# A change to a kernel

A Trainium2 kernel in Tile. Each change is traced through the code before it is run; then its result is given, and at the end why.

## The inputs

The reference program's inputs, by name, type and shape:

~~~text
x: float32 [4, 256, 256]
ctx_512: float32 [4, 256, 64]
g_xattn: float32 [2]
g_ffn: float32 [2]
L0_xattn_W_k: float32 [64, 64]
L0_xattn_b_k: float32 [64]
L0_xattn_ln_gamma: float32 [256]
L0_xattn_ln_beta: float32 [256]
L0_ffn_router_w: float32 [8, 256]
L0_ffn_gate_w: float32 [8, 688, 256]
L0_ffn_up_w: float32 [8, 688, 256]
L0_ffn_down_w: float32 [8, 256, 688]
L1_xattn_W: float32 [1, 128]
L1_xattn_b: float32 [1]
L1_ffn_gate_w: float32 [15, 256]
L1_ffn_w1: float32 [15, 176, 256]
L1_ffn_w2: float32 [15, 256, 176]
L1_ffn_w3: float32 [15, 176, 256]
L1_ffn_sw1: float32 [176, 256]
L1_ffn_sw2: float32 [256, 176]
L1_ffn_sw3: float32 [176, 256]
~~~

## The kernel

This version passes the check below. Parts that the changes do not touch are left out, as marked.

~~~python
from contextlib import ExitStack
from itertools import islice
import concourse.bass as bass
import concourse.tile as tile
from concourse import mybir
from concourse.masks import make_identity
from concourse._compat import with_exitstack
F32 = mybir.dt.float32
BF16 = mybir.dt.bfloat16
F16 = mybir.dt.float16
I32 = mybir.dt.int32
U32 = mybir.dt.uint32
AF = mybir.ActivationFunctionType
ALU = mybir.AluOpType
AX = mybir.AxisListType
ENG = mybir.EngineType
P = 128
REM = 48
OFF = 64
CW = OFF + REM
HALF = (P - 1) / 2
ROUND = 1.5 * P * 2**23
TIE = 15 * P
SYNC = mybir.DependencyInfo(mybir.DependencyClass.Sync, mybir.DependencyReason.DATA)
# ... lines 25 to 45 left out
):
    nc = tc.nc
    B, S, H = x.shape
    D = ctxT.shape[0]
    T = B * S
    NT = T // P
    NH = 2
    TH = NT // NH
    HW = TH * P
    NHC = H // P
    NJ = S // P
    P_ASEM = 0.6
    E0, E1 = rw0.shape[2], rw1.shape[2]
    EM = max(E0, E1)
    NSM = max(-(-E * (A + C) // P) for E, (A, C) in ((E0, ROOM0), (E1, ROOM1)))
    const = ctx.enter_context(tc.tile_pool(name="const", bufs=1))
    wpool = ctx.enter_context(tc.tile_pool(name="w", bufs=1))
    rows_in = ctx.enter_context(tc.tile_pool(name="rows", bufs=1))
    small = ctx.enter_context(tc.tile_pool(name="small", bufs=2))
    dram = ctx.enter_context(tc.tile_pool(name="scratch", bufs=1, space=bass.MemoryType.DRAM))
    psum = ctx.enter_context(tc.tile_pool(name="psum", bufs=2, space=bass.MemoryType.PSUM))
    def mm_tile(name):
        return psum.tile([P, 512], F32, tag="mm", name=name, bufs=4)
    def tp_tile(name):
        return psum.tile([P, 512], F32, tag="tp", name=name, bufs=2)
    xs, xb = [], []
    for b in range(B):
        xt = const.tile([P, NJ, H], F32, tag=f"x{b}", name=f"x{b}")
        nc.sync.dma_start(out=xt, in_=x[b].rearrange("(p i) h -> p i h", i=NJ))
        xb.append(xt)
        xs += [xt[:, i, :] for i in range(NJ)]
    def weights(gu, dn, layout, name):
        cols, chunks = gu.shape[-1], dn.shape[2]
        size = {"g": 2 * NHC * cols, "d": chunks * H}
        out = {}
        for region, held in layout:
            wt = wpool.tile([P, sum(size[k] for k, _ in held)], F32, tag=region, name=f"{name}_{region}")
            at = 0
            for k, r in held:
                v = wt[:, at : at + size[k]]
                at += size[k]
                if k == "g":
                    nc.sync.dma_start(out=v, in_=gu[r].rearrange("p s c f -> p (s c f)"))
                    out[k, r] = v.rearrange("p (s c f) -> p s c f", s=2, c=NHC)
                else:
                    nc.sync.dma_start(out=v, in_=dn[r].rearrange("p n h -> p (n h)"))
                    out[k, r] = v.rearrange("p (n h) -> p n h", n=chunks)
        return out, (chunks - 1) // 2
    w0 = weights(gu0, dn0, [(f"{side}{r}", [(side, r)]) for r in range(E0 // 2) for side in "gd"], "w0")
    g_sb = const.tile([P, 4], F32, tag="gates", name="g_sb")
    rw0_sb = const.tile([P, NHC, E0], F32, tag="rw0", name="rw0_sb")
    rw1_sb = const.tile([P, NHC, E1], F32, tag="rw1", name="rw1_sb")
    ident = const.tile([P, P], F32, tag="ident", name="ident")
    make_identity(nc, ident)
    eps_x = const.tile([P, 1], F32, tag="eps_x", name="eps_x")
    nc.vector.memset(eps_x, 1e-5)
    rev = const.tile([P, EM], F32, tag="rev", name="rev")
    nc.gpsimd.iota(rev, pattern=[[-1, EM]], base=EM, channel_multiplier=0, allow_small_or_imprecise_dtypes=True)
    ones = const.tile([P, P], BF16, tag="ones", name="ones")
    nc.gpsimd.memset(ones, 1.0)
    before = const.tile([P, P], BF16, tag="before", name="before")
    nc.gpsimd.affine_select(
        out=before, in_=ones, pattern=[[1, P]], compare_op=ALU.is_gt, fill=0.0, base=0, channel_multiplier=-1
    )
    iota = const.tile([P, P], F16, tag="iota", name="iota")
    nc.gpsimd.iota(iota, pattern=[[1, P]], base=0, channel_multiplier=0, allow_small_or_imprecise_dtypes=True)
    thr = const.tile([P, NSM], F32, tag="thr", name="thr")
    nc.gpsimd.iota(thr, pattern=[[P, NSM]], base=0, channel_multiplier=0, allow_small_or_imprecise_dtypes=True)
    nth = const.tile([P, 2, NT], F32, tag="nth", name="nth")
# ... lines 115 to 122 left out
    for E, (A, C) in ((E0, ROOM0), (E1, ROOM1)):
        first = const.tile([P, E], F32, tag=f"first{E}", name=f"first{E}")
        nc.gpsimd.iota(first, pattern=[[A, E]], base=0, channel_multiplier=0, allow_small_or_imprecise_dtypes=True)
        extra = const.tile([P, E], F32, tag=f"extra{E}", name=f"extra{E}")
        nc.gpsimd.iota(
            extra, pattern=[[C - A, E]], base=E * A - A, channel_multiplier=0, allow_small_or_imprecise_dtypes=True
        )
        nc.gpsimd.tensor_scalar(first, first, HALF, None, ALU.subtract)
        places.append((first, extra))
    sigs = []
    xns = [dram.tile([T, H], F32, name=f"xn{n}") for n in range(2)]
    ys = [dram.tile([2 * T, H], F32, name=f"y{n}") for n in range(2)]
    tg = const.tile([P, 4], F32, tag="tg", name="tg")
    tg_x0, tg_x1, tg_f0, tg_f1 = (tg[:, n : n + 1] for n in range(4))
    c_sig = const.tile([P, 1], F32, tag="c_sig", name="c_sig")
    c_adj = const.tile([P, 1], F32, tag="c_adj", name="c_adj")
    def pair(q):
        return slice(2 * q, 2 * q + 2)
    def attend(xn, xnT, rw_sb, E, held):
        cT = held.tile([D + 1, T], F32, tag="cT", name="cT")
        nc.gpsimd.memset(cT[D : D + 1, :], 1.0)
        wk_sb = held.tile([D + 1, D], F32, tag="wk", name="wk_sb")
        nc.scalar.dma_start(out=g_sb, in_=gates.partition_broadcast(P))
        nc.scalar.dma_start(out=wk_sb, in_=wk)
        for h in range(2):
            nc.scalar.dma_start(out=cT[0:D, bass.ts(h, T // 2)], in_=ctxT[:, bass.ts(h, T // 2)])
        stack = ExitStack()
        work = stack.enter_context(tc.tile_pool(name="attn", bufs=2))
        gam = work.tile([P, S], F32, tag="gam", name="gam", bufs=1)
        nc.scalar.dma_start(out=gam, in_=gamma.partition_broadcast(P))
        bet = work.tile([P, S], F32, tag="bet", name="bet", bufs=1)
        nc.scalar.dma_start(out=bet, in_=beta.partition_broadcast(P))
        nc.scalar.dma_start(out=rw0_sb, in_=rw0)
        wij_sb = held.tile([D, 2], F32, tag="wij", name="wij_sb")
        nc.scalar.dma_start(out=wij_sb, in_=w_ij)
        bij_sb = held.tile([P, 1], F32, tag="bij", name="bij_sb")
        nc.scalar.dma_start(out=bij_sb, in_=b_ij.partition_broadcast(P))
        nc.scalar.dma_start(out=rw1_sb, in_=rw1)
        nc.scalar.activation(tg, g_sb, AF.Tanh)
        nc.scalar.preload_act_table_set("natural_log_exp_and_others")
        nc.gpsimd.tensor_scalar(gam, gam, -1.0, None, ALU.mult)
        nc.gpsimd.tensor_scalar(bet, bet, -1.0, None, ALU.mult)
        mx = work.tile([P, NT, 2], F32, tag="mx", name="mx", bufs=1)
        ex = work.tile([P, NT], F32, tag="ex", name="ex", bufs=1)
        ssq = work.tile([P, NT], F32, tag="ssq", name="ssq", bufs=1)
        rs = work.tile([P, NT], F32, tag="rs", name="rs", bufs=1)
        low = work.tile([P, NT], F32, tag="low", name="low", bufs=1)
        den = work.tile([P, NT], F32, tag="aden", name="aden", bufs=1)
        my = work.tile([P, NT, 2], F32, tag="my", name="my", bufs=1)
        ry = work.tile([P, NT], F32, tag="ry", name="ry", bufs=1)
        by = work.tile([P, NT], F32, tag="by", name="by", bufs=1)
        kvc = work.tile([D, T], F32, tag="kvc", name="kvc", bufs=1)
        lp = psum.tile([P, H], F32, tag="y", name="lp")
        kps, tps, xTs, grams, scores, zs = {}, {}, {}, {}, {}, {}
        def stats(src, to):
            st = small.tile([P, 6], F32, tag="st", name="st", bufs=4)
            n = src.shape[0]
            nc.vector.bn_stats(st[:n], src)
            nc.vector.bn_aggr(to, st[:n])
        def x_stats(b):
            for t in (2 * b, 2 * b + 1):
                stats(xs[t], mx[:, t, :])
            nc.gpsimd.tensor_scalar(
                ex[:, pair(b)], mx[:, pair(b), 1], 1e-6 * S, 1e-6 * S * 1e-5, ALU.mult, ALU.add
            )
        def flip(src, b, to):
            to[b] = tp_tile("tp")
            for k in range(2):
                for c in range(NHC):
                    nc.tensor.transpose(to[b][:, (c * 2 + k) * P : (c * 2 + k + 1) * P], src(k, c), ident)
        def flip_x(b):
            flip(lambda k, c: xs[2 * b + k][:, bass.ts(c, P)], b, tps)
        def lay_x(b):
            xTs[b] = work.tile([P, NHC, 2 * P], F32, tag="xT", name="xT")
            nc.scalar.copy(xTs[b].rearrange("p c t -> p (c t)"), tps.pop(b))
        def keys(h):
            kps[h] = mm_tile("kp")
            nc.tensor.matmul(kps[h][:D, :], lhsT=wk_sb, rhs=cT[:, bass.ts(h, 2 * S)], start=True, stop=True)
        def center(b):
            kp = kps[b // 2][:D, b % 2 * S : (b % 2 + 1) * S]
            mk = small.tile([D, 2], F32, tag="mk", name="mk", bufs=2)
            stats(kp, mk)
            nc.vector.tensor_scalar(kvc[:, bass.ts(b, S)], kp, mk[:, 0:1], None, ALU.subtract)
        def gram(b):
            tps[b, "g"] = tp_tile("gram")
            k = kvc[:, bass.ts(b, S)]
            for c in range(NHC):
                nc.tensor.matmul(
                    tps[b, "g"][:, bass.ts(c, S)], lhsT=k[:, bass.ts(c, P)], rhs=k, start=True, stop=True
                )
        def lay_gram(b):
            grams[b] = work.tile([P, NHC, S], F32, tag="gram", name="gram")
            nc.scalar.copy(grams[b].rearrange("p c t -> p (c t)"), tps.pop((b, "g")))
        def score(b):
            for k in range(2):
                s = mm_tile("score")[:, :S]
                scores[2 * b + k] = s
                for c in range(NHC):
                    nc.tensor.matmul(
                        s, lhsT=xTs[b][:, c, bass.ts(k, P)], rhs=grams[b][:, c, :], start=(c == 0), stop=(c == NHC - 1)
                    )
        def square(b):
            for t in (2 * b, 2 * b + 1):
                junk = work.tile([P, S], BF16, tag="junk", name="junk", bufs=1)
                nc.scalar.activation(
                    junk, scores[t], AF.Square, scale=float(S) ** -0.5, accum_out=ssq[:, t : t + 1]
                )
        def root(b, v, to):
            y = small.tile([P, 2], F32, tag="nr_y", name="nr_y", bufs=3)
            nc.scalar.activation(y, v, AF.Ln)
            nc.scalar.activation(y, y, AF.Exp, scale=-0.5)
            q = small.tile([P, 2], F32, tag="nr_q", name="nr_q", bufs=3)
            nc.gpsimd.tensor_tensor(q, y, y, ALU.mult)
            nc.gpsimd.tensor_tensor(q, q, v, ALU.mult)
            nc.gpsimd.tensor_scalar(q, q, -0.5, 1.5, ALU.mult, ALU.add)
            nc.gpsimd.tensor_tensor(to[:, pair(b)], y, q, ALU.mult)
        def scale_s(b):
            v = small.tile([P, 2], F32, tag="nr_v", name="nr_v", bufs=3)
            nc.gpsimd.tensor_tensor(v, ssq[:, pair(b)], ex[:, pair(b)], ALU.add)
            root(b, v, rs)
        def scaled(b):
            for t in (2 * b, 2 * b + 1):
                zs[t] = work.tile([P, S], F32, tag="z", name="z", bufs=4)
                nc.vector.scalar_tensor_tensor(zs[t], scores.pop(t), rs[:, t : t + 1], gam, ALU.mult, ALU.mult)
                nc.vector.tensor_tensor_reduce(
                    zs[t], zs[t], bet, 1.0, 3e38, ALU.add, ALU.min, low[:, t : t + 1]
                )
        def expo(b):
            for t in (2 * b, 2 * b + 1):
                nc.scalar.activation(
                    zs[t], zs[t], AF.Exp, bias=low[:, t : t + 1], scale=-1.0, accum_out=den[:, t : t + 1]
                )
        def attended(b):
            rd = small.tile([P, 2], F32, tag="rd", name="rd", bufs=2)
            nc.vector.reciprocal(rd, den[:, pair(b)])
            nc.vector.tensor_scalar(rd, rd, tg_x0, None, ALU.mult)
            for k, t in enumerate((2 * b, 2 * b + 1)):
                nc.vector.scalar_tensor_tensor(xs[t], zs.pop(t), rd[:, k : k + 1], xs[t], ALU.mult, ALU.add)
        def y_stats(b):
            for t in (2 * b, 2 * b + 1):
                stats(xs[t], my[:, t, :])
        def scale_y(b):
            v = small.tile([P, 2], F32, tag="nr_v", name="nr_v", bufs=3)
            nc.gpsimd.tensor_scalar(v, my[:, pair(b), 1], 1e-5, None, ALU.add)
            root(b, v, ry)
            nc.gpsimd.tensor_tensor(by[:, pair(b)], my[:, pair(b), 0], ry[:, pair(b)], ALU.mult)
            nc.gpsimd.tensor_scalar(by[:, pair(b)], by[:, pair(b)], -1.0, None, ALU.mult)
        def normal(b):
            for t in (2 * b, 2 * b + 1):
                if t == NT - 1:
                    nc.vector.tensor_scalar(
                        xn[:, t, :], xs[t], ry[:, t : t + 1], by[:, t : t + 1], ALU.mult, ALU.add
                    )
                else:
                    nc.scalar.activation(
                        xn[:, t, :], xs[t], AF.Identity, bias=by[:, t : t + 1], scale=ry[:, t : t + 1]
                    )
                keep(0, xn, t)
        def flip_y(b):
            flip(lambda k, c: xn[:, 2 * b + k, bass.ts(c, P)], b, tps)
        def lay_y(b):
            tv = tps.pop(b).rearrange("p (c t) -> p c t", c=NHC)
            dst = xnT[:, :, b * 2 * P : (b + 1) * 2 * P]
            if b == B - 1:
                nc.scalar.copy(dst[:, 0], tv[:, 0])
                nc.vector.tensor_copy(dst[:, 1], tv[:, 1])
            else:
                nc.vector.tensor_copy(dst, tv)
        def choose(b):
            logits_of(b, lp, xnT, rw_sb, E)
        for f, a in (
            (flip_x, 0), (lay_x, 0), (x_stats, 0), (keys, 0), (flip_x, 1), (lay_x, 1), (center, 0), (center, 1),
            (keys, 1), (x_stats, 1), (gram, 0), (lay_gram, 0), (gram, 1), (lay_gram, 1), (center, 2), (center, 3),
            (score, 0), (square, 0), (scale_s, 0), (x_stats, 2), (score, 1), (square, 1), (scale_s, 1),
            (x_stats, 3), (flip_x, 2), (lay_x, 2), (gram, 2), (lay_gram, 2),
            (scaled, 0), (expo, 0), (score, 2), (scaled, 1), (square, 2), (scale_s, 2),
            (flip_x, 3), (expo, 1), (lay_x, 3), (gram, 3), (lay_gram, 3),
            (attended, 0), (y_stats, 0), (score, 3), (scaled, 2), (square, 3), (scale_s, 3), (scale_y, 0), (normal, 0),
            (expo, 2), (attended, 1), (y_stats, 1), (flip_y, 0), (lay_y, 0), (choose, 0),
            (scaled, 3), (scale_y, 1), (normal, 1), (expo, 3), (attended, 2), (y_stats, 2),
            (flip_y, 1), (lay_y, 1), (choose, 1), (scale_y, 2), (normal, 2),
            (attended, 3), (y_stats, 3), (scale_y, 3), (flip_y, 2), (lay_y, 2), (normal, 3), (flip_y, 3),
            (choose, 2), (lay_y, 3), (choose, 3),
        ):
            f(a)
        stack.close()
        si_p = {}
        def own_scores():
            nc.vector.tensor_scalar(c_sig, tg_x1, P_ASEM, None, ALU.mult)
            nc.vector.tensor_scalar(c_adj, tg_x1, 1.0 - P_ASEM, None, ALU.mult)
            si_p[0] = mm_tile("si_p")
            for t in range(NT):
                nc.tensor.matmul(
                    si_p[0][:, t : t + 1],
                    lhsT=cT[0:D, t // NJ * S + t % NJ : (t // NJ + 1) * S : NJ],
                    rhs=wij_sb[:, 0:1],
                    start=True,
                    stop=True,
                )
        def sigmoids():
            si = held.tile([P, NT], F32, tag="si", name="si")
            nc.vector.tensor_scalar(si, si_p[0][:, :NT], bij_sb, None, ALU.add)
            wj_bc = held.tile([D, P], F32, tag="wj_bc", name="wj_bc")
            nc.vector.tensor_copy(wj_bc, wij_sb[:, 1:2].to_broadcast([D, P]))
            for h in range(2):
                sj = mm_tile("sj")
                nc.tensor.matmul(sj, lhsT=wj_bc, rhs=cT[0:D, bass.ts(h, 2 * S)], start=True, stop=True)
                for k in range(2 * NJ):
                    t = h * 2 * NJ + k
                    sg = const.tile([P, S], F32, tag=f"sig{t}", name=f"sig{t}")
# ... lines 333 to 335 left out
    def bc(v, E):
        return v.unsqueeze(2).to_broadcast([P, NT, E])
    def first_max(v, E, oh, work):
        m = small.tile([P, NT], F32, tag="m", name="m", bufs=2)
        nc.vector.tensor_reduce(m, v, AX.X, ALU.max)
        nc.vector.tensor_tensor(oh, v, bc(m, E), ALU.is_equal)
        sc = work.tile([P, NT, E], F32, tag="sc", name="sc")
        nc.vector.tensor_tensor(
            sc, oh, rev[:, :E].unsqueeze(1).to_broadcast([P, NT, E]), ALU.mult
        )
        ms = work.tile([P, NT], F32, tag="ms", name="ms")
        nc.vector.tensor_reduce(ms, sc, AX.X, ALU.max)
        nc.vector.tensor_tensor(oh, sc, bc(ms, E), ALU.is_equal)
        return m
    def top2(lg, E, oh, work):
        m1 = first_max(lg, E, oh[:, 0], work)
        rest = work.tile([P, NT, E], F32, tag="rest", name="rest")
        nc.vector.scalar_tensor_tensor(rest, oh[:, 0], -1e30, lg, ALU.mult, ALU.add)
        return m1, first_max(rest, E, oh[:, 1], work)
    def top2_distinct(lp, E, oh, both, work):
        m1 = small.tile([P, NT], F32, tag="m1", name="m1", bufs=2)
        nc.vector.tensor_reduce(m1, lp, AX.X, ALU.max)
        nc.vector.tensor_tensor(oh[:, 0], lp, bc(m1, E), ALU.is_equal)
        rest = work.tile([P, NT, E], F32, tag="rest", name="rest")
        nc.vector.scalar_tensor_tensor(rest, oh[:, 0], -1e30, lp, ALU.mult, ALU.add)
        m2 = small.tile([P, NT], F32, tag="m2", name="m2", bufs=2)
        nc.vector.tensor_reduce(m2, rest, AX.X, ALU.max)
        nc.vector.tensor_tensor(both, lp, bc(m2, E), ALU.is_ge)
        return m1, m2, lambda: nc.vector.tensor_tensor(oh[:, 1], rest, bc(m2, E), ALU.is_equal)
    def weigh0(lg, m1, m2, pk, work):
        d = work.tile([P, NT], F32, tag="d0", name="d0")
        e2 = work.tile([P, NT], F32, tag="e2", name="e2")
        den = work.tile([P, NT], F32, tag="den0", name="den0")
        def exps():
            nc.vector.tensor_tensor(d, m2, m1, ALU.subtract)
            nc.scalar.activation(e2, d, AF.Exp)
        def shares():
            nc.vector.tensor_scalar(den, e2, 1.0, None, ALU.add)
            nc.vector.reciprocal(den, den)
            nc.vector.tensor_scalar(pk[:, 0, :], den, tg_f0, None, ALU.mult)
            nc.vector.tensor_tensor(pk[:, 1, :], e2, pk[:, 0, :], ALU.mult)
        return [exps, shares]
    def weigh1(lg, m1, m2, pk, work):
        E = E1
        d = work.tile([P, NT], F32, tag="d1", name="d1")
        pr = work.tile([P, NT, E], F32, tag="pr", name="pr")
        e2 = work.tile([P, NT], F32, tag="e21", name="e21")
        den = work.tile([P, NT], F32, tag="den1", name="den1")
        def exps():
            nc.vector.tensor_tensor(lg, lg, bc(m1, E), ALU.subtract)
            nc.vector.tensor_tensor(d, m2, m1, ALU.subtract)
            nc.scalar.activation(pr, lg, AF.Exp)
            nc.scalar.activation(e2, d, AF.Exp)
        def shares():
            nc.vector.tensor_reduce(den, pr, AX.X, ALU.add)
            nc.vector.reciprocal(den, den)
            nc.vector.tensor_scalar(pk[:, 0, :], den, tg_f1, None, ALU.mult)
            nc.vector.tensor_tensor(pk[:, 1, :], e2, pk[:, 0, :], ALU.mult)
        return [exps, shares]
    def dispatch(lp, oh, n, E, A, C, NS, idx_in, idx_out, most, work, fill):
        both = work.tile([P, NT + 1, E], BF16, tag="both", name="both")
# ... lines 397 to 413 left out
        excess = work.tile([1, 2], F32, tag="excess", name="excess")
        odd = work.tile([1, E], F32, tag="odd", name="odd")
# ... lines 416 to 421 left out
        row = work.tile([P, NT, E], F32, tag="row", name="row")
        nc.vector.tensor_tensor(row, rank, first, ALU.add)
        far = work.tile([P, NT, E], F32, tag="far", name="far")
        nc.vector.scalar_tensor_tensor(far, rank, float(A), extra, ALU.is_ge, ALU.mult)
        nc.vector.tensor_tensor(row, row, far, ALU.add)
        own = work.tile([P, 2, NT, E], F32, tag="own", name="own")
        nc.vector.tensor_tensor(own, oh, row.unsqueeze(1).to_broadcast([P, 2, NT, E]), ALU.mult)
        dest = work.tile([P, 2 * NT], F32, tag="dest", name="dest")
        nc.vector.tensor_reduce(dest, own.rearrange("p k t e -> p (k t) e"), AX.X, ALU.add)
        sf = work.tile([P, 2 * NT], F32, tag="sf", name="sf")
        nc.vector.tensor_scalar(sf, dest, ROUND, ROUND, ALU.add, ALU.subtract)
        jf = work.tile([P, 2 * NT], F32, tag="jf", name="jf")
        nc.vector.scalar_tensor_tensor(jf, dest, HALF, sf, ALU.add, ALU.subtract)
        mark = work.tile([P, 2 * NT, NS], F16, tag="mark", name="mark")
# ... lines 436 to 445 left out
        for m in range(2 * NT):
            am = work.tile([P, P], F16, tag="am", name="am", bufs=6)
# ... lines 448 to 454 left out
    def gate_up_steps(x, w, e, nf, a, work):
# ... lines 456 to 458 left out
        def sl_tile():
            return work.tile([P, n], F32, tag=f"sl{n}", name="sl")
        def whole(f):
            col = CW + (j * nf + f) * P
            ps = []
            for side in range(2):
                pt = mm_tile("gu")[:, :n]
                for c in range(NHC):
                    nc.tensor.matmul(
                        pt, lhsT=g[:, side, c, col : col + P], rhs=x[:, c, :], start=(c == 0), stop=(c == NHC - 1)
                    )
                ps.append(pt)
            kept[f] = sl_tile(), ps[1]
            nc.scalar.activation(kept[f][0], ps[0], AF.Silu)
        def whole_product(f):
            sl, up = kept.pop(f)
            nc.vector.tensor_tensor(a[:, f, :], sl, up, ALU.mult)
# ... lines 476 to 490 left out
        def rest_product():
            sl, pt = kept.pop(nf)
            r = slice(j * OFF, j * OFF + REM)
            nc.vector.tensor_tensor(a[r, nf, :], sl[:REM], pt[OFF : OFF + REM, :n], ALU.mult)
        steps = [(lambda f=f: whole(f), lambda f=f: whole_product(f)) for f in range(nf)]
        return steps + [(rest, rest_product)]
    def gate_up(x, w, e, nf, a, work, between=lambda: None):
        for mm, product in gate_up_steps(x, w, e, nf, a, work):
            mm()
            product()
            between()
    def down(y, parts, w, nf):
        whole = len(parts) == 1
        at = 0
        places_in_y = []
        for _, _, cols in parts:
# ... lines 507 to 520 left out
    def y_tile():
        return psum.tile([P, H], F32, tag="y", name="y")
    def sorted_picks(n, w, nf, E, A, C, NS, idx_in, idx_out, meanwhile):
        G = P // C
        scatters = []
        straight = G == 2
        with tc.tile_pool(name=f"slots{n}", bufs=2, reuse_waits="tile") as work:
            acts = [work.tile([P, nf + 1, A + C], F32, tag=f"a{k}", name=f"a{k}", bufs=1) for k in range(4 if straight else 2)]
            tails = None
            if not straight:
                tails = work.tile([P, nf + 1, P], F32, tag="tails", name="tails", bufs=1)
            def gathered(s):
                xg = rows_in.tile([P, H], F32, tag="xg", name="xg", bufs=5)
                nc.gpsimd.indirect_dma_start(
                    out=xg,
                    out_offset=None,
                    in_=xns[n],
                    in_offset=bass.IndirectOffsetOnAxis(ap=idx_in[:, s : s + 1].bitcast(U32), axis=0),
                )
                return xg
            def turned(xg):
                tp = tp_tile("tpx")
                for c in range(NHC):
                    nc.tensor.transpose(tp[:, bass.ts(c, P)], xg[:, bass.ts(c, P)], ident)
                return tp[:, : NHC * P].rearrange("p (c t) -> p c t", c=NHC)
            def returned(s, y, rows):
                yo = work.tile([P, H], F32, tag="yo", name="yo", bufs=5 if straight else 3)
# ... lines 548 to 559 left out
            def fetch(e):
                if e % G == 0:
                    rows_of[e, "tail"] = gathered(E * A // P + e // G)
                for b in range(A // P):
                    rows_of[e, b] = gathered(e * A // P + b)
            def load_steps(e):
                def shared_slot():
                    tp = turned(rows_of.pop((e, "tail")))
                    for q in range(min(G, E - e)):
                        xe[e + q] = work.tile([P, NHC, A + C], F32, tag="xe", name="xe", bufs=G + 2)
                        nc.vector.tensor_copy(xe[e + q][:, :, A:], tp[:, :, q * C : (q + 1) * C])
                def own_slot(b):
                    nc.vector.tensor_copy(xe[e][:, :, b * P : (b + 1) * P], turned(rows_of.pop((e, b))))
                steps = [shared_slot] if e % G == 0 else []
                return steps + [lambda b=b: own_slot(b) for b in range(A // P)]
# ... lines 575 to 628 left out
    def all_rows(n, w, nf, E, oh):
        with tc.tile_pool(name=f"dense{n}", bufs=2) as work:
            xn = work.tile([P, NT, H], F32, tag="xn", name="xn_d", bufs=1)
            nc.gpsimd.dma_start(out=xn, in_=xns[n].rearrange("(p t) h -> p t h", t=NT))
            acc = work.tile([P, NT, 2, H], F32, tag="acc", name="acc", bufs=1)
            nc.vector.memset(acc, 0.0)
            acts = [work.tile([P, nf + 1, 256], F32, tag=f"a{k}", name="a_d", bufs=1) for k in range(2)]
            for a in acts:
                nc.vector.memset(a[:, nf, :], 0.0)
            for h in range(T // 256):
                xnT = work.tile([P, NHC, 256], F32, tag="xnT", name="xnT_d", bufs=1)
# ... lines 640 to 658 left out
    def returns(n, scatters, work, bufs):
        tiles = []
        yv = ys[n].rearrange("(p t k) h -> t p k h", t=NT, k=2)
        for t in range(NT):
            yt = work.tile([P, 2, H], F32, tag="yt", name="yt", bufs=bufs)
            ld = (nc.sync, nc.scalar)[t % 2].dma_start(out=yt, in_=yv[t])
            for sc in scatters:
                tc.add_manual_dep(ld.ins, sc.ins.name, SYNC, reason="its rows may come from any slot")
            tiles.append(yt)
        return tiles
    def logits_of(q, lp, xnT, rw_sb, E):
        for t in (2 * q, 2 * q + 1):
            for c in range(NHC):
                nc.tensor.matmul(
                    lp[:, t * E : (t + 1) * E],
                    lhsT=xnT[:, c, bass.ts(t, P)],
                    rhs=rw_sb[:, c, :],
                    start=(c == 0),
                    stop=(c == NHC - 1),
                )
    def keep(n, xn, t):
        nc.sync.dma_start(out=xns[n].rearrange("(p t) h -> t p h", t=NT)[t], in_=xn[:, t, :])
    def diagonals(pk, dg):
        def one(t, k):
            nc.scalar.activation(dg[:, k, t, :], ident, AF.Copy, scale=pk[:, k, t : t + 1])
        return [lambda t=t, k=k: one(t, k) for t in range(NT) for k in range(2)]
    def mix(scatters, dg, xn, xnT, rw_sb, E, work, mw):
        yts = returns(0, scatters, mw, NT)
        mv = work.tile([P, NT, 2], F32, tag="mv_x", name="mv_x")
        sd = work.tile([P, NT], F32, tag="sd_x", name="sd_x")
        r = work.tile([P, NT], F32, tag="r_x", name="r_x")
        s = work.tile([P, NT], F32, tag="s_x", name="s_x")
        mz = work.tile([P, NT, 2], F32, tag="mv_z", name="mv_z")
        sz = work.tile([P, NT], F32, tag="sd_z", name="sd_z")
        rz = work.tile([P, NT], F32, tag="r_z", name="r_z")
        bz = work.tile([P, NT], F32, tag="b_z", name="b_z")
        lp = psum.tile([P, H], F32, tag="y", name="lp")
        sums, turned = {}, {}
        def add(t):
            sums[t] = mm_tile("sum")[:, :H]
            for k, (lhsT, rhs) in enumerate(
                ((ident, xs[t]), (dg[:, 0, t, :], yts[t][:, 0, :]), (dg[:, 1, t, :], yts[t][:, 1, :]))
            ):
                nc.tensor.matmul(sums[t], lhsT=lhsT, rhs=rhs, start=(k == 0), stop=(k == 2))
        def stats(src, to, t):
            st = work.tile([P, 6], F32, tag="st", name="st_m", bufs=4)
            nc.vector.bn_stats(st, src)
            nc.vector.bn_aggr(to[:, t, :], st)
        def dev_x(q):
            nc.scalar.activation(sd[:, pair(q)], mv[:, pair(q), 1], AF.Sqrt, bias=eps_x)
        def scale_x(q):
            nc.vector.reciprocal(r[:, pair(q)], sd[:, pair(q)])
            nc.vector.tensor_scalar(s[:, pair(q)], r[:, pair(q)], c_adj, 1.0, ALU.mult, ALU.add)
        def mixed(t):
            nc.vector.scalar_tensor_tensor(xs[t], sums[t], s[:, t : t + 1], sigs[t], ALU.mult, ALU.add)
        def dev_z(q):
            nc.scalar.activation(sz[:, pair(q)], mz[:, pair(q), 1], AF.Sqrt, bias=eps_x)
        def scale_z(q):
            nc.vector.reciprocal(rz[:, pair(q)], sz[:, pair(q)])
            nc.vector.scalar_tensor_tensor(
                bz[:, pair(q)], mz[:, pair(q), 0], -1.0, rz[:, pair(q)], ALU.mult, ALU.mult
            )
        def normal(t):
            if t == NT - 1:
                nc.vector.tensor_scalar(
                    xn[:, t, :], xs[t], mz[:, t, 0:1], rz[:, t : t + 1], ALU.subtract, ALU.mult
                )
            else:
                nc.scalar.activation(
                    xn[:, t, :], xs[t], AF.Identity, bias=bz[:, t : t + 1], scale=rz[:, t : t + 1]
                )
            keep(1, xn, t)
        def turn(q):
            turned[q] = tp_tile("tpm")
            for k in range(2):
                for c in range(NHC):
                    nc.tensor.transpose(
                        turned[q][:, (c * 2 + k) * P : (c * 2 + k + 1) * P], xn[:, 2 * q + k, bass.ts(c, P)], ident
                    )
        def lay(q):
            tv = turned.pop(q).rearrange("p (c t) -> p c t", c=NHC)
            dst = xnT[:, :, q * 2 * P : (q + 1) * 2 * P]
            if q == NT // 2 - 1:
                nc.scalar.copy(dst[:, 0], tv[:, 0])
                nc.vector.tensor_copy(dst[:, 1], tv[:, 1])
            elif q == NT // 2 - 2:
                nc.vector.tensor_copy(dst, tv)
            else:
                nc.scalar.copy(dst, tv)
        def choose(q):
            logits_of(q, lp, xnT, rw_sb, E)
        def sx(t):
            stats(sums[t], mv, t)
        def sz_(t):
            stats(xs[t], mz, t)
        for f, a in (
            (add, 0), (add, 1), (add, 2), (add, 3),
            (sx, 0), (sx, 1), (dev_x, 0), (sx, 2), (scale_x, 0), (mixed, 0), (mixed, 1), (add, 4), (add, 5),
            (sx, 3), (dev_x, 1), (sz_, 0), (sz_, 1), (dev_z, 0), (scale_x, 1), (mixed, 2), (mixed, 3),
            (add, 6), (add, 7), (scale_z, 0), (normal, 0), (normal, 1),
            (sx, 4), (sx, 5), (dev_x, 2), (sz_, 2), (sz_, 3), (dev_z, 1), (turn, 0), (lay, 0), (choose, 0),
            (scale_x, 2), (mixed, 4), (mixed, 5), (scale_z, 1), (normal, 2), (normal, 3),
            (sx, 6), (sx, 7), (dev_x, 3), (sz_, 4), (sz_, 5), (dev_z, 2), (turn, 1), (lay, 1), (choose, 1),
            (scale_x, 3), (mixed, 6), (mixed, 7), (scale_z, 2), (normal, 4), (normal, 5),
            (sz_, 6), (sz_, 7), (dev_z, 3), (turn, 2), (scale_z, 3), (normal, 6), (normal, 7), (lay, 2),
# ... lines 764 to 766 left out
        def last_term():
            b = work.tile([P, NT], F32, tag="b_x", name="b_x")
            nc.vector.scalar_tensor_tensor(b, mv[:, :, 0], -1.0, r, ALU.mult, ALU.mult)
            nc.vector.tensor_scalar(b, b, c_adj, None, ALU.mult)
            for t in range(NT):
                nc.scalar.activation(xs[t], xs[t], AF.Identity, bias=b[:, t : t + 1])
        return lp, last_term, [[], [], []]
    def experts(n, w, E, room, rw_sb, weigh, before_it, shared=None):
        w, nf = w
        A, C = room
        NS = -(-E * (A + C) // P)
        pk = small.tile([P, 2, NT], F32, tag="pk", name=f"pk{n}", bufs=1)
        oh = small.tile([P, 2, NT, E], F32, tag=f"oh{n}", name=f"oh{n}", bufs=1)
        idx_in = small.tile([P, NSM], I32, tag="idx_in", name="idx_in", bufs=1)
        idx_out = small.tile([P, NSM], I32, tag="idx_out", name="idx_out", bufs=1)
        most = small.tile([1, 1], I32, tag="most", name="most", bufs=1)
        lg = small.tile([P, NT, E], F32, tag=f"lg{n}", name=f"lg{n}", bufs=1)
        with (
            tc.tile_pool(name=f"norm{n}", bufs=1) as norm,
            tc.manual_schedule(engines={ENG.PE, ENG.Activation, ENG.DVE}),
        ):
            xn = norm.tile([P, NT, H], F32, tag="xn", name="xn_f")
            xnT = norm.tile([P, NHC, T], F32, tag="xnT", name="xnT_f")
            lp, later, fills = before_it(xn, xnT, rw_sb, E, norm)
            with (
                tc.tile_pool(name=f"route{n}", bufs=1, reuse_waits="tile") as work,
                tc.tile_pool(name=f"shared{n}", bufs=2, reuse_waits="tile") as sh,
            ):
                if shared is not None:
                    acts = [sh.tile([P, nf + 1, HW], F32, tag="a", name="a_s") for _ in range(NH)]
                    for a in acts:
                        nc.gpsimd.memset(a[:, nf, :], 0.0)
                    steps = [
                        gate_up_steps(xnT[:, :, h * HW : (h + 1) * HW], w, shared, nf, acts[h], sh)
                        for h in range(NH)
                    ]
                    (g0, r0), (g1, r1) = steps
                    fills = [[g0[0]], [r0[0], g0[1], g1[0]], [r1[0], r0[1], g1[1], r1[1]]]
                def fill(k):
                    for step in fills[k]:
                        step()
# ... lines 808 to 814 left out
                if shared is not None:
                    for t in range(NT):
                        h, k = divmod(t, TH)
                        y = y_tile()
                        down(y, [(shared, acts[h], slice(k * P, (k + 1) * P))], w, nf)
                        nc.vector.scalar_tensor_tensor(xs[t], y, tg_f1, xs[t], ALU.mult, ALU.add)
        dg = None
        if n == 0:
            dg = const.tile([P, 2, NT, P], F32, tag="dg", name="dg")
        with tc.tile_pool(name=f"weigh{n}", bufs=1, reuse_waits="tile") as work:
            behind = []
            if n == 0:
                behind = diagonals(pk, dg) + [
                    lambda sg=sg: nc.vector.tensor_scalar(sg, sg, c_sig, None, ALU.mult) for sg in sigs
                ]
            held = nc.values_load(
                most[0:1, 0:1], min_val=0, max_val=2**26, skip_runtime_bounds_check_because="a count of tokens"
            )
            with tc.If(held <= A + C) as fits, tc.manual_schedule(engines={ENG.PE, ENG.Activation, ENG.DVE}):
                aside = weigh(lg, m1, m2, pk, work) + behind
                scatters = sorted_picks(n, w, nf, E, A, C, NS, idx_in, idx_out, aside)
# ... lines 836 to 841 left out
    scatters, _, dg = experts(0, w0, E0, ROOM0, rw0_sb, weigh0, attend)
# ... lines 843 to 854 left out
    def mixed_norm(xn, xnT, rw_sb, E, work):
        with tc.tile_pool(name="mix", bufs=1) as mw:
            return mix(scatters, dg, xn, xnT, rw_sb, E, work, mw)
    scatters1, pk, _ = experts(1, w1, E1, ROOM1, rw1_sb, weigh1, mixed_norm, E1)
    with tc.tile_pool(name="back", bufs=1) as work:
# ... lines 860 to 870 left out
def _pack(gate, up, down):
    import numpy as np
    E, F, H = gate.shape
# ... lines 874 to 878 left out
        for side, w in enumerate((gate, up)):
# ... lines 880 to 888 left out
def kernel(**inputs):
# ... lines 890 to 893 left out
    D = v["ctx_512"].shape[-1]
    H = v["x"].shape[-1]
    def rows(w):
        return w.T.reshape(H // P, P, -1).transpose(1, 0, 2)
    gu0, dn0 = _pack(v["L0_ffn_gate_w"], v["L0_ffn_up_w"], v["L0_ffn_down_w"])
# ... lines 899 to 921 left out
    for name, a in given.items():
        a = np.ascontiguousarray(a)
        arrays[f"in_{name}_dram"] = a
        args.append(
            nc.dram_tensor(
# ... lines 927 to 929 left out
    args.append(nc.dram_tensor("out_dram", v["x"].shape, F32, kind="ExternalOutput").ap())
# ... lines 931 to 935 left out
~~~

## The check

Each version is built for the chip and then run in the instruction-level simulator with its race detector on. The run must end, and the outputs must be finite and agree with the reference within bounds. A version can fail by a data race, a semaphore race, a deadlock, NaN or inf, wrong values, a read of memory that it has not written, or a refusal by the build. The simulator fills memory that was never written with NaN and refuses most reads of bytes that still belong to an earlier tile. Tile gives a tile its slot at its first write; tiles of one tag take their slots in the order in which the code first writes them, while other ready work may be reordered; a deadlock over slots is found when the kernel is built.

## Change 1, to the kernel above

~~~diff
--- before.py
+++ after.py
@@ -68,12 +68,16 @@
         return psum.tile([P, 512], F32, tag="mm", name=name, bufs=4)
     def tp_tile(name):
         return psum.tile([P, 512], F32, tag="tp", name=name, bufs=2)
+    early = ExitStack()
+    cT = early.enter_context(tc.tile_pool(name="ctx", bufs=1)).tile([D + 1, T], F32, tag="cT", name="cT")
     xs, xb = [], []
     for b in range(B):
         xt = const.tile([P, NJ, H], F32, tag=f"x{b}", name=f"x{b}")
         nc.sync.dma_start(out=xt, in_=x[b].rearrange("(p i) h -> p i h", i=NJ))
         xb.append(xt)
         xs += [xt[:, i, :] for i in range(NJ)]
+        if b < 2:
+            nc.sync.dma_start(out=cT[0:D, bass.ts(b, T // 2)], in_=ctxT[:, bass.ts(b, T // 2)])
     def weights(gu, dn, layout, name):
         cols, chunks = gu.shape[-1], dn.shape[2]
         size = {"g": 2 * NHC * cols, "d": chunks * H}
@@ -91,7 +95,9 @@
                     nc.sync.dma_start(out=v, in_=dn[r].rearrange("p n h -> p (n h)"))
                     out[k, r] = v.rearrange("p (n h) -> p n h", n=chunks)
         return out, (chunks - 1) // 2
-    w0 = weights(gu0, dn0, [(f"{side}{r}", [(side, r)]) for r in range(E0 // 2) for side in "gd"], "w0")
+    def weights0(pairs):
+        return weights(gu0, dn0, [(f"{side}{r}", [(side, r)]) for r in pairs for side in "gd"], "w0")
+    w0 = weights0(range(E0 // 2 - 1))
     g_sb = const.tile([P, 4], F32, tag="gates", name="g_sb")
     rw0_sb = const.tile([P, NHC, E0], F32, tag="rw0", name="rw0_sb")
     rw1_sb = const.tile([P, NHC, E1], F32, tag="rw1", name="rw1_sb")
@@ -136,16 +142,14 @@
     tg_x0, tg_x1, tg_f0, tg_f1 = (tg[:, n : n + 1] for n in range(4))
     c_sig = const.tile([P, 1], F32, tag="c_sig", name="c_sig")
     c_adj = const.tile([P, 1], F32, tag="c_adj", name="c_adj")
+    ry = const.tile([P, NT], F32, tag="ry", name="ry")
     def pair(q):
         return slice(2 * q, 2 * q + 2)
     def attend(xn, xnT, rw_sb, E, held):
-        cT = held.tile([D + 1, T], F32, tag="cT", name="cT")
         nc.gpsimd.memset(cT[D : D + 1, :], 1.0)
         wk_sb = held.tile([D + 1, D], F32, tag="wk", name="wk_sb")
+        nc.scalar.dma_start(out=wk_sb, in_=wk)
         nc.scalar.dma_start(out=g_sb, in_=gates.partition_broadcast(P))
-        nc.scalar.dma_start(out=wk_sb, in_=wk)
-        for h in range(2):
-            nc.scalar.dma_start(out=cT[0:D, bass.ts(h, T // 2)], in_=ctxT[:, bass.ts(h, T // 2)])
         stack = ExitStack()
         work = stack.enter_context(tc.tile_pool(name="attn", bufs=2))
         gam = work.tile([P, S], F32, tag="gam", name="gam", bufs=1)
@@ -154,14 +158,17 @@
         nc.scalar.dma_start(out=bet, in_=beta.partition_broadcast(P))
         nc.scalar.dma_start(out=rw0_sb, in_=rw0)
         wij_sb = held.tile([D, 2], F32, tag="wij", name="wij_sb")
-        nc.scalar.dma_start(out=wij_sb, in_=w_ij)
+        nc.gpsimd.dma_start(out=wij_sb, in_=w_ij)
         bij_sb = held.tile([P, 1], F32, tag="bij", name="bij_sb")
-        nc.scalar.dma_start(out=bij_sb, in_=b_ij.partition_broadcast(P))
-        nc.scalar.dma_start(out=rw1_sb, in_=rw1)
+        nc.gpsimd.dma_start(out=bij_sb, in_=b_ij.partition_broadcast(P))
+        nc.gpsimd.dma_start(out=rw1_sb, in_=rw1)
         nc.scalar.activation(tg, g_sb, AF.Tanh)
         nc.scalar.preload_act_table_set("natural_log_exp_and_others")
         nc.gpsimd.tensor_scalar(gam, gam, -1.0, None, ALU.mult)
         nc.gpsimd.tensor_scalar(bet, bet, -1.0, None, ALU.mult)
+        part = work.tile([P, P], F32, tag="part", name="part", bufs=1)
+        nc.gpsimd.memset(part, 1.0 / H)
+        rwc = held.tile([P, NHC, E], F32, tag="rwc", name="rwc")
         mx = work.tile([P, NT, 2], F32, tag="mx", name="mx", bufs=1)
         ex = work.tile([P, NT], F32, tag="ex", name="ex", bufs=1)
         ssq = work.tile([P, NT], F32, tag="ssq", name="ssq", bufs=1)
@@ -169,11 +176,10 @@
         low = work.tile([P, NT], F32, tag="low", name="low", bufs=1)
         den = work.tile([P, NT], F32, tag="aden", name="aden", bufs=1)
         my = work.tile([P, NT, 2], F32, tag="my", name="my", bufs=1)
-        ry = work.tile([P, NT], F32, tag="ry", name="ry", bufs=1)
         by = work.tile([P, NT], F32, tag="by", name="by", bufs=1)
         kvc = work.tile([D, T], F32, tag="kvc", name="kvc", bufs=1)
         lp = psum.tile([P, H], F32, tag="y", name="lp")
-        kps, tps, xTs, grams, scores, zs = {}, {}, {}, {}, {}, {}
+        kps, tps, xTs, yTs, gps, grams, scores, vs, ys_, zs = ({} for _ in range(10))
         def stats(src, to):
             st = small.tile([P, 6], F32, tag="st", name="st", bufs=4)
             n = src.shape[0]
@@ -193,8 +199,15 @@
         def flip_x(b):
             flip(lambda k, c: xs[2 * b + k][:, bass.ts(c, P)], b, tps)
         def lay_x(b):
-            xTs[b] = work.tile([P, NHC, 2 * P], F32, tag="xT", name="xT")
+            xTs[b] = work.tile([P, NHC, 2 * P], F32, tag="xT", name="xT", bufs=4)
             nc.scalar.copy(xTs[b].rearrange("p c t -> p (c t)"), tps.pop(b))
+        def router():
+            mp = tp_tile("mp")
+            for c in range(NHC):
+                nc.tensor.matmul(mp[:, :E], lhsT=part, rhs=rw_sb[:, c, :], start=(c == 0), stop=(c == NHC - 1))
+            nc.vector.tensor_tensor(
+                rwc, rw_sb, mp[:, :E].unsqueeze(1).to_broadcast([P, NHC, E]), ALU.subtract
+            )
         def keys(h):
             kps[h] = mm_tile("kp")
             nc.tensor.matmul(kps[h][:D, :], lhsT=wk_sb, rhs=cT[:, bass.ts(h, 2 * S)], start=True, stop=True)
@@ -204,18 +217,17 @@
             stats(kp, mk)
             nc.vector.tensor_scalar(kvc[:, bass.ts(b, S)], kp, mk[:, 0:1], None, ALU.subtract)
         def gram(b):
-            tps[b, "g"] = tp_tile("gram")
+            gps[b] = mm_tile("gram")
             k = kvc[:, bass.ts(b, S)]
             for c in range(NHC):
-                nc.tensor.matmul(
-                    tps[b, "g"][:, bass.ts(c, S)], lhsT=k[:, bass.ts(c, P)], rhs=k, start=True, stop=True
-                )
+                nc.tensor.matmul(gps[b][:, bass.ts(c, S)], lhsT=k[:, bass.ts(c, P)], rhs=k, start=True, stop=True)
         def lay_gram(b):
             grams[b] = work.tile([P, NHC, S], F32, tag="gram", name="gram")
-            nc.scalar.copy(grams[b].rearrange("p c t -> p (c t)"), tps.pop((b, "g")))
+            nc.scalar.copy(grams[b].rearrange("p c t -> p (c t)"), gps.pop(b))
         def score(b):
+            both = mm_tile("score")
             for k in range(2):
-                s = mm_tile("score")[:, :S]
+                s = both[:, bass.ts(k, S)]
                 scores[2 * b + k] = s
                 for c in range(NHC):
                     nc.tensor.matmul(
@@ -227,19 +239,20 @@
                 nc.scalar.activation(
                     junk, scores[t], AF.Square, scale=float(S) ** -0.5, accum_out=ssq[:, t : t + 1]
                 )
-        def root(b, v, to):
-            y = small.tile([P, 2], F32, tag="nr_y", name="nr_y", bufs=3)
+        def rough_root(v):
+            y = small.tile([P, 2], F32, tag="nr_y", name="nr_y", bufs=4)
             nc.scalar.activation(y, v, AF.Ln)
             nc.scalar.activation(y, y, AF.Exp, scale=-0.5)
-            q = small.tile([P, 2], F32, tag="nr_q", name="nr_q", bufs=3)
-            nc.gpsimd.tensor_tensor(q, y, y, ALU.mult)
-            nc.gpsimd.tensor_tensor(q, q, v, ALU.mult)
-            nc.gpsimd.tensor_scalar(q, q, -0.5, 1.5, ALU.mult, ALU.add)
-            nc.gpsimd.tensor_tensor(to[:, pair(b)], y, q, ALU.mult)
-        def scale_s(b):
-            v = small.tile([P, 2], F32, tag="nr_v", name="nr_v", bufs=3)
-            nc.gpsimd.tensor_tensor(v, ssq[:, pair(b)], ex[:, pair(b)], ALU.add)
-            root(b, v, rs)
+            return y
+        def root_s(b):
+            vs[b] = small.tile([P, 2], F32, tag="nr_v", name="nr_v", bufs=4)
+            nc.vector.tensor_tensor(vs[b], ssq[:, pair(b)], ex[:, pair(b)], ALU.add)
+            ys_[b] = rough_root(vs[b])
+        def newton(b):
+            q = small.tile([P, 2], F32, tag="nr_q", name="nr_q", bufs=2)
+            nc.vector.tensor_tensor(q, ys_[b], ys_[b], ALU.mult)
+            nc.vector.scalar_tensor_tensor(q, q, -0.5, vs[b], ALU.mult, ALU.mult)
+            nc.vector.scalar_tensor_tensor(rs[:, pair(b)], q, 1.5, ys_[b], ALU.add, ALU.mult)
         def scaled(b):
             for t in (2 * b, 2 * b + 1):
                 zs[t] = work.tile([P, S], F32, tag="z", name="z", bufs=4)
@@ -262,49 +275,50 @@
             for t in (2 * b, 2 * b + 1):
                 stats(xs[t], my[:, t, :])
         def scale_y(b):
-            v = small.tile([P, 2], F32, tag="nr_v", name="nr_v", bufs=3)
+            v = small.tile([P, 2], F32, tag="ny_v", name="ny_v", bufs=3)
             nc.gpsimd.tensor_scalar(v, my[:, pair(b), 1], 1e-5, None, ALU.add)
-            root(b, v, ry)
+            y = rough_root(v)
+            q = small.tile([P, 2], F32, tag="ny_q", name="ny_q", bufs=3)
+            nc.gpsimd.tensor_tensor(q, y, y, ALU.mult)
+            nc.gpsimd.tensor_tensor(q, q, v, ALU.mult)
+            nc.gpsimd.tensor_scalar(q, q, -0.5, 1.5, ALU.mult, ALU.add)
+            nc.gpsimd.tensor_tensor(ry[:, pair(b)], y, q, ALU.mult)
             nc.gpsimd.tensor_tensor(by[:, pair(b)], my[:, pair(b), 0], ry[:, pair(b)], ALU.mult)
             nc.gpsimd.tensor_scalar(by[:, pair(b)], by[:, pair(b)], -1.0, None, ALU.mult)
         def normal(b):
             for t in (2 * b, 2 * b + 1):
-                if t == NT - 1:
-                    nc.vector.tensor_scalar(
-                        xn[:, t, :], xs[t], ry[:, t : t + 1], by[:, t : t + 1], ALU.mult, ALU.add
-                    )
-                else:
-                    nc.scalar.activation(
-                        xn[:, t, :], xs[t], AF.Identity, bias=by[:, t : t + 1], scale=ry[:, t : t + 1]
-                    )
+                nc.scalar.activation(
+                    xn[:, t, :], xs[t], AF.Identity, bias=by[:, t : t + 1], scale=ry[:, t : t + 1]
+                )
                 keep(0, xn, t)
         def flip_y(b):
-            flip(lambda k, c: xn[:, 2 * b + k, bass.ts(c, P)], b, tps)
+            flip(lambda k, c: xs[2 * b + k][:, bass.ts(c, P)], b, tps)
         def lay_y(b):
+            yTs[b] = work.tile([P, NHC, 2 * P], F32, tag="yT", name="yT")
             tv = tps.pop(b).rearrange("p (c t) -> p c t", c=NHC)
-            dst = xnT[:, :, b * 2 * P : (b + 1) * 2 * P]
             if b == B - 1:
-                nc.scalar.copy(dst[:, 0], tv[:, 0])
-                nc.vector.tensor_copy(dst[:, 1], tv[:, 1])
+                nc.scalar.copy(yTs[b][:, 0], tv[:, 0])
+                nc.vector.tensor_copy(yTs[b][:, 1], tv[:, 1])
             else:
-                nc.vector.tensor_copy(dst, tv)
+                nc.scalar.copy(yTs[b], tv)
         def choose(b):
-            logits_of(b, lp, xnT, rw_sb, E)
-        for f, a in (
-            (flip_x, 0), (lay_x, 0), (x_stats, 0), (keys, 0), (flip_x, 1), (lay_x, 1), (center, 0), (center, 1),
-            (keys, 1), (x_stats, 1), (gram, 0), (lay_gram, 0), (gram, 1), (lay_gram, 1), (center, 2), (center, 3),
-            (score, 0), (square, 0), (scale_s, 0), (x_stats, 2), (score, 1), (square, 1), (scale_s, 1),
-            (x_stats, 3), (flip_x, 2), (lay_x, 2), (gram, 2), (lay_gram, 2),
-            (scaled, 0), (expo, 0), (score, 2), (scaled, 1), (square, 2), (scale_s, 2),
-            (flip_x, 3), (expo, 1), (lay_x, 3), (gram, 3), (lay_gram, 3),
-            (attended, 0), (y_stats, 0), (score, 3), (scaled, 2), (square, 3), (scale_s, 3), (scale_y, 0), (normal, 0),
-            (expo, 2), (attended, 1), (y_stats, 1), (flip_y, 0), (lay_y, 0), (choose, 0),
-            (scaled, 3), (scale_y, 1), (normal, 1), (expo, 3), (attended, 2), (y_stats, 2),
-            (flip_y, 1), (lay_y, 1), (choose, 1), (scale_y, 2), (normal, 2),
-            (attended, 3), (y_stats, 3), (scale_y, 3), (flip_y, 2), (lay_y, 2), (normal, 3), (flip_y, 3),
-            (choose, 2), (lay_y, 3), (choose, 3),
+            logits_of(b, lp, yTs.pop(b), rwc, E)
+        for f, *a in (
+            (flip_x, 0), (router,), (x_stats, 0), (flip_x, 1), (lay_x, 0), (x_stats, 1), (keys, 0), (lay_x, 1),
+            (x_stats, 2), (keys, 1), (center, 0), (flip_x, 2), (center, 1), (gram, 0), (lay_x, 2),
+            (center, 2), (gram, 1), (lay_gram, 0), (center, 3), (score, 0), (lay_gram, 1), (x_stats, 3),
+            (score, 1), (square, 0), (gram, 2), (root_s, 0), (square, 1), (newton, 0), (flip_x, 3),
+            (scaled, 0), (gram, 3), (lay_gram, 2), (root_s, 1), (score, 2), (lay_gram, 3), (newton, 1),
+            (expo, 0), (scaled, 1), (square, 2), (attended, 0), (lay_x, 3), (root_s, 2), (score, 3),
+            (expo, 1), (newton, 2), (flip_y, 0), (scaled, 2), (square, 3), (lay_y, 0), (attended, 1),
+            (root_s, 3), (choose, 0), (expo, 2), (newton, 3), (y_stats, 0), (flip_y, 1), (scaled, 3),
+            (lay_y, 1), (scale_y, 0), (choose, 1), (attended, 2), (expo, 3), (flip_y, 2), (normal, 0),
+            (attended, 3), (lay_y, 2), (y_stats, 1), (choose, 2), (y_stats, 2), (scale_y, 1), (flip_y, 3),
+            (y_stats, 3), (scale_y, 2), (lay_y, 3), (normal, 1), (choose, 3), (normal, 2), (scale_y, 3),
+            (normal, 3),
         ):
-            f(a)
+            f(*a)
+        w0[0].update(weights0([E0 // 2 - 1])[0])
         stack.close()
         si_p = {}
         def own_scores():
@@ -368,6 +382,7 @@
         den = work.tile([P, NT], F32, tag="den0", name="den0")
         def exps():
             nc.vector.tensor_tensor(d, m2, m1, ALU.subtract)
+            nc.vector.tensor_tensor(d, d, ry, ALU.mult)
             nc.scalar.activation(e2, d, AF.Exp)
         def shares():
             nc.vector.tensor_scalar(den, e2, 1.0, None, ALU.add)
@@ -666,12 +681,13 @@
                 tc.add_manual_dep(ld.ins, sc.ins.name, SYNC, reason="its rows may come from any slot")
             tiles.append(yt)
         return tiles
-    def logits_of(q, lp, xnT, rw_sb, E):
-        for t in (2 * q, 2 * q + 1):
+    def logits_of(q, lp, xT, rw_sb, E):
+        for k in range(2):
+            t = 2 * q + k
             for c in range(NHC):
                 nc.tensor.matmul(
                     lp[:, t * E : (t + 1) * E],
-                    lhsT=xnT[:, c, bass.ts(t, P)],
+                    lhsT=xT[:, c, bass.ts(k, P)],
                     rhs=rw_sb[:, c, :],
                     start=(c == 0),
                     stop=(c == NHC - 1),
@@ -746,7 +762,7 @@
             else:
                 nc.scalar.copy(dst, tv)
         def choose(q):
-            logits_of(q, lp, xnT, rw_sb, E)
+            logits_of(q, lp, xnT[:, :, q * 2 * P : (q + 1) * 2 * P], rw_sb, E)
         def sx(t):
             stats(sums[t], mv, t)
         def sz_(t):
@@ -783,10 +799,10 @@
         lg = small.tile([P, NT, E], F32, tag=f"lg{n}", name=f"lg{n}", bufs=1)
         with (
             tc.tile_pool(name=f"norm{n}", bufs=1) as norm,
-            tc.manual_schedule(engines={ENG.PE, ENG.Activation, ENG.DVE}),
+            tc.manual_schedule(engines={ENG.PE, ENG.Activation, ENG.DVE, ENG.SP}),
         ):
             xn = norm.tile([P, NT, H], F32, tag="xn", name="xn_f")
-            xnT = norm.tile([P, NHC, T], F32, tag="xnT", name="xnT_f")
+            xnT = norm.tile([P, NHC, T], F32, tag="xnT", name="xnT_f") if n else None
             lp, later, fills = before_it(xn, xnT, rw_sb, E, norm)
             with (
                 tc.tile_pool(name=f"route{n}", bufs=1, reuse_waits="tile") as work,
@@ -820,6 +836,7 @@
                         nc.vector.scalar_tensor_tensor(xs[t], y, tg_f1, xs[t], ALU.mult, ALU.add)
         dg = None
         if n == 0:
+            early.close()
             dg = const.tile([P, 2, NT, P], F32, tag="dg", name="dg")
         with tc.tile_pool(name=f"weigh{n}", bufs=1, reuse_waits="tile") as work:
             behind = []
~~~

### Trace

1. The diff, in order.
   - `early`/`ctx` pool: `cT` [D+1, T] moves out of `held`. Its two halves load on `nc.sync` between the `x` loads.
   - `weights0`: pairs 0..E0//2-2 load first. The last pair loads after the step list, into `w0[0]`.
   - `ry` moves from `attn` to `const`.
   - `attend` DMAs: `wk` goes first, and `wij`, `bij`, `rw1` move to gpsimd.
   - New `part` [P,P] and `rwc` [P,NHC,E]; `router` uses a "tp" bank.
   - `xT` gets 4 bufs. `gram` moves from "tp" to "mm". `score` puts two results in one "mm" bank.
   - `root` splits into `rough_root`, `root_s`, `newton` (DVE) and a Pool chain in `scale_y`, with tags `nr_*`, `ny_*`.
   - `normal` is all on ACT. `flip_y` turns `xs`, `lay_y` fills `yT` (2 bufs), and `choose` uses `rwc`.
   - New step list. `weigh0` multiplies `d` by `ry`. `logits_of` indexes by `k`.
   - SP joins `manual_schedule`, `xnT` is None for n=0, and `early.close()` precedes `dg`.

2. Shapes. `flip` writes columns up to NHC*2*P of a 512-column tile, and `gram` writes NHC*S. The schedule runs b=0..3. With NHC=2, S=256, NJ=2, B=4, T=1024, NT=8, every such write fits one bank. PSUM totals mm 4 + tp 2 + y 2 = 8 banks, unchanged.

3. `cT`. Does every row have a writer before `keys`? Rows 0..D-1 come from two DMAs (b=0 and 1, columns 0..511 and 512..1023), and row D comes from `nc.gpsimd.memset(cT[D : D + 1, :], 1.0)`. `keys(h)` reads columns h*512..h*512+511 of all 65 or so rows after both in the trace, so the dependency exists. `own_scores` and `sigmoids` still find `cT` by closure; `sigmoids` also allocates from `held`, which is the `norm` pool, so it must run before `norm` closes. `early.close()` comes after `norm` closes. Pool nesting is last in, first out: `ctx` opened before `norm`, `norm` gone, then `ctx` closes, then `weigh` opens. This closes.

4. "tp" slots, two of them, with PE and ACT orders fixed. flip_x0 holds tile 1 and `mp` is tile 2. flip_x1 (tile 3) is traced before `(lay_x, 0)`. Could it wait for something behind it? `mp`'s only reader, the DVE subtract, is already traced and waits only on the router matmuls and `rw_sb`. Even if tile 3 took tile 1's slot, `lay_x0` on ACT needs only flip_x0. There is no cycle. Later: flip_x2 follows lay_x0 and lay_x1; flip_x3 follows lay_x2; flip_y0 follows lay_x3; flip_y1, 2, 3 each follow the previous lay_y. At most two are live.

5. "mm" slots, four. kp0, kp1, gram0, gram1 are tiles 1..4.
   - score0 (5) follows center1 (frees 1), lay_gram0 (3), center3 (2).
   - score1 is 6, gram2 is 7.
   - gram3 (8) comes after `scaled(0)`, which frees 5, and after lay_gram1, which freed 4.
   - score2 (9) finds 6, 7, 8, with 7 freed by lay_gram2 and 5 already freed.
   - score3 (10) follows `scaled(1)`, which frees 6, and lay_gram3.
   Under rotating or free-pool assignment each wait points backward in the trace.

6. Two score groups in one bank. Does the second `start=True` damage the first? The Trainium skill's PSUM page says a first matmul clears bits over the bank, not data, and the loss arises only for a group still open. Group k=0 runs both c=0 and c=1 before k=1 begins, and nothing adds to it later. ACT `square` and DVE `scaled` touch the same bank as PE; Tile orders same-bank pairs within a tensor. `scaled(b)` also needs `newton(b)`, which needs both squares. It holds.

7. Other rotations.
   - `grams` bufs 2: gram2's copy follows score0, and gram3's follows score1.
   - `z` bufs 4: scaled2 needs z0 and z1, released by attended0, earlier on DVE; scaled3 follows attended1.
   - `yT` bufs 2: lay_y2 follows choose0, lay_y3 follows choose1.
   - `nr_y` bufs 4: scale_y0 is the fifth user, after newton0; scale_y3, the eighth, follows newton3.
   - `ny_v`, `ny_q` bufs 3: the fourth user waits on scale_y0's Pool and ACT work, all earlier.
   - `nr_q` bufs 2 is all DVE.

8. Order of data in place. Is `xs` changed before a reader of the old value? x_stats 0..3 precede attended0; flip_x3 precedes attended3; each flip_x(b) precedes attended(b). flip_y(0) follows attended0, flip_y(1) follows attended1, flip_y2 follows attended2, flip_y3 follows attended3. y_stats, scale_y and normal follow for each b; for b=3 they are y_stats3, scale_y3, normal3. `scaled`, `expo`, `attended` are in order for every b.

9. Arithmetic. `mp[m,e]` = Σ over p,c of rw/H, the mean of column e on every partition. So y·(rw−mean) = Σ(y−mean(y))·rw. The normalised logit is this times `ry`, which is positive, so `top2_distinct` keeps the same order. m1 and m2 carry no factor; the added `d*ry` restores it before Exp. Column t of `ry` matches column t of `d`, both [P, NT]. `weigh0` does not read `lg`. Newton: q = y²·(−0.5)·v, then (q+1.5)·y, equal to the old chain. Layout: `lp` column block t=2q+k reads `xT[:, c, ts(k,P)]`, matching flip's (c*2+k) blocks; `mix` passes the slice starting at q*2*P. Only rounding changes, so a near-tied pick is a small risk.

10. Operands. The router subtract has one PSUM input. Newton and `root_s` are SBUF only, and `part`'s memset is SBUF. Pool touches no PSUM. The moved gpsimd DMAs are plain copies, which SWDGE allows.

11. SP in program order. Could an early SP instruction wait on a later one? In phase 0 it carries eight `keep` stores, each after its `normal`, then the last weight pair into fresh tags. `w0[0].update` changes the dict that `w, nf = w` bound, so later expert steps see those keys. In `mix`, the `returns` loads have NT slots and depend on scatters from the previous phase; keeps follow. Hidden `dispatch` and `sorted_picks` lines are not guessed at.

12. `xnT` None: `attend` no longer indexes it, and the shared branch runs only when `shared` is given, for n=1. Space in the attend phase: `xT` +4096, `yT` +4096, `part` +512, `xnT` −8192, plus small tiles of a few hundred bytes; `cT` is unchanged in size. The absolute total cannot be formed from the printed lines.

13. Weighing. No fault was met. The riskiest access is flip_x1 taking a "tp" slot before `lay_x(0)`, closed by the router's DVE subtract traced before it and by `lay_x(0)` needing only flip_x0. The rest of the doubt is rounding in picks, SBUF space and hidden lines. The forecast is a pass.

Verdict before the run: it passes the check (chance of passing: 85 in 100).

### Result

The version passed the check.

## Why change 1 passed

A near version deadlocked:

~~~text
DeadlockException: Deadlock detected!
Tile xT_245 (needed by I-246, InstTensorCopy from kernel.py::203) is waiting for a slot of tag 'xT' (without tag= or offset=, a tile's tag is its name) of pool 'attn' (bufs=2); all of that tag's slots are held by xT_205, xT_216.
Tile w1_g0_3988 (needed by I-3989, InstDMACopy from kernel.py::92) is waiting for a slot of tag 'g0' of pool 'w' (bufs=1); all of that tag's slots are held by w0_g0_86.
Tile w1_g1_3993 (needed by I-3994, InstDMACopy from kernel.py::95) is waiting for a slot of tag 'g1' of pool 'w' (bufs=1); all of that tag's slots are held by w0_g1_90.
[cut]
~~~

From that version to this one:

~~~diff
--- before.py
+++ after.py
@@ -200,5 +200,5 @@
             flip(lambda k, c: xs[2 * b + k][:, bass.ts(c, P)], b, tps)
         def lay_x(b):
-            xTs[b] = work.tile([P, NHC, 2 * P], F32, tag="xT", name="xT")
+            xTs[b] = work.tile([P, NHC, 2 * P], F32, tag="xT", name="xT", bufs=4)
             nc.scalar.copy(xTs[b].rearrange("p c t -> p (c t)"), tps.pop(b))
         def router():
~~~

The riskiest place is the `xT` rotation under a fixed ACT order. The new list reads `(flip_x, 2), (center, 1), (gram, 0), (lay_x, 2)` and only later `(lay_gram, 0)` and `(score, 0)`. The first two `xT` tiles are read last by `score(0)` and `score(1)`. With two slots, the copy in `lay_x(2)` needs the slot that `score(0)` frees. `score(0)` on PE needs `grams[0]`, written by `lay_gram(0)`, which sits behind `lay_x(2)` on ACT under `tc.manual_schedule`. That is a cycle.

The message matches: `xT_245` waits with `bufs=2`, held by `xT_205` and `xT_216`. These are likely the tiles of `lay_x(2)`, `lay_x(0)` and `lay_x(1)`. The waiting `w1_g0_3988` and `w1_g1_3993` are likely consequences of the stall.

The only line that differs is `name="xT", bufs=4)`. It gives the four calls of `lay_x` a slot each, so none waits. In the kernel before the change two slots sufficed, because `(lay_x, 2)` stood after `(score, 0)` and `(score, 1)`, and `(lay_x, 3)` after `(score, 2)`. The deciding rule comes from the message and the code: all slots of a tag held, and the releaser needing work placed behind the waiter in a fixed engine order.

On a chip. No chip run of this version is shown, and a pass in the simulator leaves that open.

The trace in hindsight. The forecast was right. The trace missed the weakest point, though: step 1 notes `xT` "gets 4 bufs" and step 12 counts its 4096 bytes, but step 7 walks `grams`, `z`, `yT`, `nr_y`, `ny_*` and `nr_q` without `xT`. Step 13 names the "tp" slot as riskiest, while the near run shows `xT` fails with two slots. Steps 4 and 5 recount correctly and close the PSUM rotations.

Step 3's "65 or so rows" is loose; the code gives D+1, and D is 64 by the shape of `ctx_512`, so 65 rows. Step 3 on `sigmoids`, step 9 on `top2_distinct` being the picker and step 11 on the later SP order lean on left-out lines. The pass settles the doubts about space, pool nesting and rounding in the picks for the check only.

To carry over. When a step list under a manual schedule is reordered, walk every rotated tag, SBUF as well as PSUM: count the tiles written before the first one's last reader, and check that this reader needs nothing queued behind the waiting write on its engine.
